# A change to a kernel

A Trainium2 kernel in Tile. Each change is traced through the code before it is run; then its result is given, and at the end why.

## The kernel

This version passes the check below.

~~~python
from contextlib import ExitStack
import numpy as np
import concourse.bass as bass
import concourse.tile as tile
from concourse import mybir
from concourse._compat import with_exitstack
F32 = mybir.dt.float32
BF16 = mybir.dt.bfloat16
AF = mybir.ActivationFunctionType
ALU = mybir.AluOpType
AX = mybir.AxisListType
P = 128
MAGIC = 12582912.0
BIG = 3.0e38
FRONT_STEPS = 28
@with_exitstack
def adaln_ffn_kernel(ctx: ExitStack, tc: tile.TileContext, t: dict, out: bass.AP):
    nc = tc.nc
    x = t["x"]
    B, S, C = x.shape
    J = S // P
    KC = C // P
    FF = t["w1T"].shape[1]
    KF = FF // P
    NF = FF // 512
    NE = t["We"].shape[0]
    NBLK = 8
    BS = S // NBLK
    TAPS = t["cond"].shape[0]
    PAD = TAPS - 1
    assert B * NBLK == P and P % BS == 0 and J * P == S
    x_v = x.rearrange("b (j p) c -> b p j c", p=P)
    out_v = out.rearrange("b (j p) c -> b p j c", p=P)
    const = ctx.enter_context(tc.tile_pool(name="const", bufs=1))
    big = ctx.enter_context(tc.tile_pool(name="big", bufs=2))
    xp = ctx.enter_context(tc.tile_pool(name="xp", bufs=3))
    small = ctx.enter_context(tc.tile_pool(name="small", bufs=4))
    dram = ctx.enter_context(tc.tile_pool(name="dram", bufs=1, space=bass.MemoryType.DRAM))
    ps_mm = ctx.enter_context(tc.tile_pool(name="ps_mm", bufs=3, space=bass.MemoryType.PSUM))
    ps_e = ctx.enter_context(tc.tile_pool(name="ps_e", bufs=2, space=bass.MemoryType.PSUM))
    ps_o = ctx.enter_context(tc.tile_pool(name="ps_o", bufs=1, space=bass.MemoryType.PSUM))
    ps_t = ctx.enter_context(tc.tile_pool(name="ps_t", bufs=2, space=bass.MemoryType.PSUM))
    def psum(pool, shape, dtype=F32):
        return pool.tile(shape, dtype, name="acc_ps", tag="ps")
    ident = const.tile([P, P], F32, name="ident")
    nc.sync.dma_start(out=ident, in_=t["ident"])
    blk = const.tile([P, t["blk"].shape[1]], F32, name="blk")
    nc.sync.dma_start(out=blk, in_=t["blk"])
    batch_of = const.tile([P, B], F32, name="batch_of")
    nc.sync.dma_start(out=batch_of, in_=t["batch_of"])
    descend = const.tile([P, NE], F32, name="descend")
    nc.sync.dma_start(out=descend, in_=t["descend"])
    ident16 = const.tile([P, P], BF16, name="ident16")
    nc.vector.tensor_copy(ident16, ident)
    ones = const.tile([P, P], F32, name="ones")
    nc.vector.memset(ones, 1.0)
    neg_half = const.tile([P, J], F32, name="neg_half")
    nc.vector.memset(neg_half, -0.5)
    neg_magic = const.tile([P, 1], F32, name="neg_magic")
    nc.vector.memset(neg_magic, -MAGIC)
    gamma = const.tile([P, C], F32, name="gamma")
    beta = const.tile([P, C], F32, name="beta")
    taps = const.tile([P, KC, TAPS], F32, name="taps")
    wr = const.tile([P, KC, NE], F32, name="wr")
    be = const.tile([NE, C], F32, name="be")
    w1q = const.tile([P, KC, FF], BF16, name="w1q")
    w2q = const.tile([P, KC, FF], BF16, name="w2q")
    w3q = const.tile([P, KF, C], BF16, name="w3q")
    wm = [const.tile([P, 1], F32, name=f"wm{i}") for i in range(3)]
    def inv_sqrt(y, a):
        nc.gpsimd.tensor_tensor(y, a, neg_half[: a.shape[0], : a.shape[1]], ALU.pow)
    proj_d = dram.tile([B, C], F32, name="proj_d")
    with tc.tile_pool(name="cond", bufs=1) as cp:
        wk = cp.tile([P, KC, C], F32, name="wk")
        nc.scalar.dma_start(out=wk, in_=t["WkT"].rearrange("(k p) f -> p k f", p=P))
        wo = cp.tile([P, KC, C], F32, name="wo")
        rw = cp.tile([P, C], F32, name="rw")
        query = cp.tile([P, C], F32, name="query")
        nc.scalar.dma_start(out=rw, in_=t["rms_w"].partition_broadcast(P))
        nc.scalar.dma_start(out=query, in_=t["cond"][1].partition_broadcast(P))
        nc.scalar.dma_start(out=wo, in_=t["WoT"].rearrange("(k p) f -> p k f", p=P))
        br_ps = psum(ps_o, [P, C])
        for b in range(B):
            xt = xp.tile([P, J, C], F32, tag="x")
            nc.sync.dma_start(out=xt, in_=x_v[b])
            for j in range(J):
                n = b * J + j
                first = (P // BS) * n
                nc.tensor.matmul(
                    br_ps,
                    lhsT=blk[:, P - first : 2 * P - first],
                    rhs=xt[:, j, :],
                    start=(n == 0),
                    stop=(n == B * J - 1),
                )
        br = cp.tile([P, C], F32, name="br")
        nc.scalar.copy(br, br_ps)
        brT_ps = psum(ps_t, [P, KC, P])
        for k in range(KC):
            nc.tensor.transpose(brT_ps[:, k, :], br[:, bass.ts(k, P)], ident)
        brT = cp.tile([P, KC, P], F32, name="brT")
        nc.vector.tensor_copy(brT, brT_ps)
        keys_ps = psum(ps_mm, [P, C])
        for k in range(KC):
            nc.tensor.matmul(
                keys_ps, lhsT=brT[:, k, :], rhs=wk[:, k, :], start=(k == 0), stop=(k == KC - 1)
            )
        keys = cp.tile([P, C], F32, name="keys")
        kss = small.tile([P, 1], F32, tag="s1")
        nc.scalar.activation(keys, keys_ps, AF.Square, accum_out=kss)
        krms = small.tile([P, 1], F32, tag="s1")
        nc.vector.tensor_scalar(krms, kss, 1.0 / C, 1e-6, ALU.mult, ALU.add)
        kinv = small.tile([P, 1], F32, tag="s1")
        inv_sqrt(kinv, krms)
        keysn = cp.tile([P, C], F32, name="keysn")
        nc.vector.scalar_tensor_tensor(keysn, keys_ps, kinv, rw, ALU.mult, ALU.mult)
        keysq = cp.tile([P, C], F32, name="keysq")
        nc.vector.tensor_tensor(keysq, keysn, query, ALU.mult)
        score = small.tile([P, 1], F32, tag="s1")
        nc.vector.tensor_reduce(score, keysq, AX.X, ALU.add)
        row_ps = psum(ps_t, [1, P])
        nc.tensor.matmul(row_ps, lhsT=score, rhs=ident, start=True, stop=True)
        row = cp.tile([1, B, NBLK], F32, name="row")
        nc.vector.tensor_copy(row.rearrange("o b n -> o (b n)"), row_ps)
        rmax = cp.tile([1, B, 1], F32, name="rmax")
        nc.vector.tensor_reduce(rmax, row, AX.X, ALU.max)
        rsub = cp.tile([1, B, NBLK], F32, name="rsub")
        nc.vector.tensor_tensor(rsub, row, rmax.broadcast_to([1, B, NBLK]), ALU.subtract)
        rexp = cp.tile([1, B, NBLK], F32, name="rexp")
        nc.scalar.activation(rexp, rsub, AF.Exp)
        rsum = cp.tile([1, B, 1], F32, name="rsum")
        nc.vector.tensor_reduce(rsum, rexp, AX.X, ALU.add)
        rinv = cp.tile([1, B, 1], F32, name="rinv")
        nc.vector.reciprocal(rinv, rsum)
        attn = cp.tile([1, B, NBLK], F32, name="attn")
        nc.vector.tensor_tensor(attn, rexp, rinv.broadcast_to([1, B, NBLK]), ALU.mult)
        col_ps = psum(ps_t, [P, 1])
        nc.tensor.matmul(
            col_ps, lhsT=attn.rearrange("o b n -> o (b n)"), rhs=ones[0:1, 0:1], start=True, stop=True
        )
        col = small.tile([P, 1], F32, tag="s1")
        nc.vector.tensor_copy(col, col_ps)
        amat = cp.tile([P, B], F32, name="amat")
        nc.vector.tensor_scalar(amat, batch_of, col, None, ALU.mult)
        att_ps = psum(ps_t, [P, KC, B])
        for k in range(KC):
            nc.tensor.matmul(
                att_ps[:, k, :], lhsT=br[:, bass.ts(k, P)], rhs=amat, start=True, stop=True
            )
        att = cp.tile([P, KC, B], F32, name="att")
        nc.vector.tensor_copy(att, att_ps)
        proj_ps = psum(ps_mm, [B, C])
        for k in range(KC):
            nc.tensor.matmul(
                proj_ps, lhsT=att[:, k, :], rhs=wo[:, k, :], start=(k == 0), stop=(k == KC - 1)
            )
        proj = cp.tile([B, C], F32, name="proj")
        nc.vector.tensor_copy(proj, proj_ps)
        nc.sync.dma_start(out=proj_d, in_=proj)
    CH = 4
    for i, (src, wq) in enumerate((("w1T", w1q), ("w2T", w2q), ("w3T", w3q))):
        width = (t[src].shape[0] // P) * t[src].shape[1]
        cw = width // CH
        st = big.tile([P, width], F32, tag="big")
        kk = t[src].shape[0] // P // CH
        for c in range(CH):
            nc.gpsimd.dma_start(
                out=st[:, bass.ts(c, cw)].rearrange("p (k f) -> p k f", k=kk),
                in_=t[src][c * kk * P : (c + 1) * kk * P, :].rearrange("(k p) f -> p k f", p=P),
            )
        part = small.tile([P, CH], F32, tag="part")
        for c in range(CH):
            nc.vector.tensor_reduce(
                part[:, c : c + 1], st[:, bass.ts(c, cw)], AX.X, ALU.add, apply_absolute_value=True
            )
        tot_ps = psum(ps_t, [P, CH])
        nc.tensor.matmul(tot_ps, lhsT=ones, rhs=part, start=True, stop=True)
        tot = small.tile([P, 1], F32, tag="s1")
        nc.vector.tensor_reduce(tot, tot_ps, AX.X, ALU.add)
        nc.vector.tensor_scalar(wm[i], tot, 1.0 / (P * width), 1e-5, ALU.mult, ALU.max)
        wscale = small.tile([P, 1], F32, tag="s1")
        nc.vector.reciprocal(wscale, wm[i])
        wq_f = wq.rearrange("p k f -> p (k f)")
        for c in range(CH):
            s = st[:, bass.ts(c, cw)]
            nc.vector.tensor_scalar(s, s, wscale, 1.0, ALU.mult, ALU.min)
            nc.vector.tensor_scalar(s, s, -1.0, MAGIC, ALU.max, ALU.add)
            nc.scalar.activation(wq_f[:, bass.ts(c, cw)], s, AF.Identity, bias=neg_magic)
    nc.sync.dma_start(out=gamma, in_=t["ln_g"].partition_broadcast(P))
    nc.sync.dma_start(out=beta, in_=t["ln_b"].partition_broadcast(P))
    nc.sync.dma_start(out=taps, in_=t["condT"].rearrange("(k p) n -> p k n", p=P))
    nc.sync.dma_start(out=wr, in_=t["Wr"].rearrange("(k p) e -> p k e", p=P))
    nc.sync.dma_start(out=be, in_=t["be"])
    we = []
    EH = NE // 2
    for hf in range(2):
        w = big.tile([P, EH, KC, C], F32, tag="big")
        for e in range(EH):
            nc.gpsimd.dma_start(
                out=w[:, e], in_=t["We"][hf * EH + e].rearrange("(k p) f -> p k f", p=P)
            )
        we += [w[:, e] for e in range(EH)]
    wide = ctx.enter_context(tc.tile_pool(name="wide", bufs=2))
    one = ctx.enter_context(tc.tile_pool(name="one", bufs=1))
    def quant_scale(ss, mx, width, n):
        ms = small.tile([P, n], F32, tag=f"ms{n}")
        nc.gpsimd.tensor_scalar(ms, ss, 1.0 / width, 1e-6, ALU.mult, ALU.add)
        r = small.tile([P, n], F32, tag=f"r{n}")
        inv_sqrt(r, ms)
        am = small.tile([P, n], F32, tag=f"am{n}")
        nc.vector.tensor_tensor(am, mx, r, ALU.mult)
        dq = small.tile([P, n], F32, tag=f"dq{n}")
        nc.vector.tensor_scalar(dq, am, 1e-5, 1.0 / 127.0, ALU.max, ALU.mult)
        iq = small.tile([P, n], F32, tag=f"iq{n}")
        nc.vector.reciprocal(iq, dq)
        sc = small.tile([P, n], F32, tag=f"sc{n}")
        nc.vector.tensor_tensor(sc, iq, r, ALU.mult)
        return sc, dq
    rows = [{} for _ in range(B)]
    def ffn(b):
        row = rows[b]
        xt = row["x"] = xp.tile([P, J, C], F32, tag="x", name="xt")
        nc.sync.dma_start(out=xt, in_=x_v[b])
        pb = one.tile([P, C], F32, tag="pb")
        nc.sync.dma_start(out=pb, in_=proj_d[b].partition_broadcast(P))
        y = wide.tile([P, J, C], F32, tag="y")
        st = small.tile([P, J, 6], F32, tag="bn")
        mv = small.tile([P, J, 2], F32, tag="mv")
        for j in range(J):
            nc.gpsimd.tensor_tensor(y[:, j, :], xt[:, j, :], pb, ALU.add)
            nc.vector.bn_stats(st[:, j, :], y[:, j, :])
            nc.vector.bn_aggr(mv[:, j, :], st[:, j, :])
        ve = small.tile([P, J], F32, tag="ve")
        nc.gpsimd.tensor_scalar(ve, mv[:, :, 1], 1e-6, 1.0, ALU.add, ALU.mult)
        rstd = small.tile([P, J], F32, tag="rstd")
        inv_sqrt(rstd, ve)
        q = wide.tile([P, J, C], BF16, tag="q")
        ss = small.tile([P, J], F32, tag="ss")
        for j in range(J):
            yj = y[:, j, :]
            nc.vector.scalar_tensor_tensor(yj, yj, mv[:, j, 0:1], gamma, ALU.subtract, ALU.mult)
            nc.vector.scalar_tensor_tensor(yj, yj, rstd[:, j : j + 1], beta, ALU.mult, ALU.add)
            nc.scalar.activation(q[:, j, :], yj, AF.Square, accum_out=ss[:, j : j + 1])
        mx = small.tile([P, J], F32, tag="mx")
        nc.vector.tensor_reduce(mx, y, AX.X, ALU.max, apply_absolute_value=True)
        sc, dq = quant_scale(ss, mx, C, J)
        c1 = small.tile([P, J], F32, tag="c1")
        nc.vector.tensor_scalar(c1, dq, wm[0], None, ALU.mult)
        c2 = small.tile([P, J], F32, tag="c2")
        nc.vector.tensor_scalar(c2, dq, wm[1], None, ALU.mult)
        for j in range(J):
            yj = y[:, j, :]
            nc.vector.tensor_scalar(yj, yj, sc[:, j : j + 1], MAGIC, ALU.mult, ALU.add)
        nc.scalar.activation(q, y, AF.Identity, bias=neg_magic)
        yield
        qT_ps = psum(ps_t, [P, KC, S], BF16)
        for k in range(KC):
            for j in range(J):
                nc.tensor.transpose(
                    qT_ps[:, k, bass.ts(j, P)], q[:, j, bass.ts(k, P)], ident16
                )
        qT = wide.tile([P, KC, S], BF16, tag="qT")
        nc.scalar.copy(qT, qT_ps)
        yield
        x1T = row["x1T"] = wide.tile([P, KC, PAD + S], F32, tag="x1T", name="x1T")
        nc.gpsimd.memset(x1T[:, :, 0:PAD], 0.0)
        for j in range(J):
            h = wide.tile([P, FF], F32, tag="h")
            for n in range(NF):
                a_ps = psum(ps_mm, [P, 512])
                for k in range(KC):
                    nc.tensor.matmul(
                        a_ps, lhsT=qT[:, k, bass.ts(j, P)], rhs=w1q[:, k, bass.ts(n, 512)],
                        start=(k == 0), stop=(k == KC - 1),
                    )
                b_ps = psum(ps_mm, [P, 512])
                for k in range(KC):
                    nc.tensor.matmul(
                        b_ps, lhsT=qT[:, k, bass.ts(j, P)], rhs=w2q[:, k, bass.ts(n, 512)],
                        start=(k == 0), stop=(k == KC - 1),
                    )
                g = wide.tile([P, 512], F32, tag="g")
                nc.scalar.activation(g, a_ps, AF.Silu, scale=c1[:, j : j + 1])
                nc.vector.scalar_tensor_tensor(
                    h[:, bass.ts(n, 512)], b_ps, c2[:, j : j + 1], g, ALU.mult, ALU.mult
                )
                if n % 2:
                    yield
            hq = one.tile([P, FF], BF16, tag="hq")
            hss = small.tile([P, 1], F32, tag="hss")
            nc.scalar.activation(hq, h, AF.Square, accum_out=hss)
            hmx = small.tile([P, 1], F32, tag="hmx")
            nc.vector.tensor_reduce(hmx, h, AX.X, ALU.max, apply_absolute_value=True)
            hsc, hdq = quant_scale(hss, hmx, FF, 1)
            c3 = small.tile([P, 1], F32, tag="c3")
            nc.vector.tensor_tensor(c3, hdq, wm[2], ALU.mult)
            nc.vector.tensor_scalar(h, h, hsc, MAGIC, ALU.mult, ALU.add)
            nc.scalar.activation(hq, h, AF.Identity, bias=neg_magic)
            yield
            hqT = one.tile([P, KF, P], BF16, tag="hqT")
            for hf in range(2):
                hT_ps = psum(ps_t, [P, KF // 2, P], BF16)
                for k in range(KF // 2):
                    nc.tensor.transpose(
                        hT_ps[:, k, :], hq[:, bass.ts(hf * (KF // 2) + k, P)], ident16
                    )
                nc.scalar.copy(hqT[:, hf * (KF // 2) : (hf + 1) * (KF // 2), :], hT_ps)
            o_ps = psum(ps_o, [P, C])
            for k in range(KF):
                nc.tensor.matmul(
                    o_ps, lhsT=hqT[:, k, :], rhs=w3q[:, k, :], start=(k == 0), stop=(k == KF - 1)
                )
            xj = xt[:, j, :]
            nc.vector.scalar_tensor_tensor(xj, o_ps, c3, xj, ALU.mult, ALU.add)
            yield
            xT_ps = psum(ps_t, [P, KC, P])
            for k in range(KC):
                nc.tensor.transpose(xT_ps[:, k, :], xj[:, bass.ts(k, P)], ident)
            nc.scalar.copy(x1T[:, :, PAD + j * P : PAD + (j + 1) * P], xT_ps)
    def conv(b):
        row = rows[b]
        x1T = row["x1T"]
        cv = row["cv"] = wide.tile([P, KC, S], F32, tag="cv", name="cv")
        for n in range(TAPS):
            for k in range(KC):
                xs, w = x1T[:, k, n : n + S], taps[:, k, n : n + 1]
                if n == 0:
                    nc.vector.tensor_scalar(cv[:, k, :], xs, w, None, ALU.mult)
                else:
                    nc.vector.scalar_tensor_tensor(
                        cv[:, k, :], xs, w, cv[:, k, :], ALU.mult, ALU.add
                    )
            yield
    full = [P, J, NE]
    desc_b = descend.unsqueeze(1).broadcast_to(full)
    def top(v, n):
        m = small.tile([P, J, 1], F32, tag=f"m{n}")
        nc.vector.tensor_reduce(m, v, AX.X, ALU.max)
        eq = small.tile(full, F32, tag="eq")
        nc.vector.tensor_tensor(eq, v, m.broadcast_to(full), ALU.is_equal)
        nc.vector.tensor_tensor(eq, eq, desc_b, ALU.mult)
        lead = small.tile([P, J, 1], F32, tag="lead")
        nc.vector.tensor_reduce(lead, eq, AX.X, ALU.max)
        sel = small.tile(full, F32, tag=f"sel{n}")
        nc.vector.tensor_tensor(sel, eq, lead.broadcast_to(full), ALU.is_equal)
        return m, sel
    def route(b):
        row = rows[b]
        cv = row["cv"]
        lg_ps = psum(ps_o, [P, J, NE])
        for j in range(J):
            for k in range(KC):
                nc.tensor.matmul(
                    lg_ps[:, j, :], lhsT=cv[:, k, bass.ts(j, P)], rhs=wr[:, k, :],
                    start=(k == 0), stop=(k == KC - 1),
                )
        lg = small.tile(full, F32, tag="lg")
        nc.vector.tensor_copy(lg, lg_ps)
        m1, sel1 = top(lg, 1)
        rest = small.tile(full, F32, tag="rest")
        nc.vector.scalar_tensor_tensor(rest, sel1, -BIG, lg, ALU.mult, ALU.add)
        m2, sel2 = top(rest, 2)
        dm = small.tile([P, J, 1], F32, tag="dm")
        nc.vector.tensor_tensor(dm, m2, m1, ALU.subtract)
        ex = small.tile([P, J, 1], F32, tag="ex")
        nc.scalar.activation(ex, dm, AF.Exp)
        den = small.tile([P, J, 1], F32, tag="den")
        nc.vector.tensor_scalar(den, ex, 1.0, None, ALU.add)
        g1 = small.tile([P, J, 1], F32, tag="g1")
        nc.vector.reciprocal(g1, den)
        g2 = small.tile([P, J, 1], F32, tag="g2")
        nc.vector.tensor_tensor(g2, ex, g1, ALU.mult)
        gate = row["gate"] = small.tile(full, F32, tag="gate", name="gate")
        nc.vector.tensor_tensor(gate, sel1, g1.broadcast_to(full), ALU.mult)
        nc.vector.tensor_tensor(sel2, sel2, g2.broadcast_to(full), ALU.mult)
        nc.vector.tensor_tensor(gate, gate, sel2, ALU.add)
    def experts(b):
        row = rows[b]
        xt, cv, gate = row["x"], row["cv"], row["gate"]
        for j in range(J):
            gT_ps = psum(ps_t, [NE, P])
            nc.tensor.transpose(gT_ps, gate[:, j, :], ident)
            gT = small.tile([NE, P], F32, tag="gT")
            nc.scalar.copy(gT, gT_ps)
            bias_ps = psum(ps_o, [P, C])
            nc.tensor.matmul(bias_ps, lhsT=gT, rhs=be, start=True, stop=True)
            acc = wide.tile([P, C], F32, tag="acc")
            nc.vector.tensor_tensor(acc, bias_ps, xt[:, j, :], ALU.add)
            for e in range(NE):
                e_ps = psum(ps_e, [P, C])
                for k in range(KC):
                    nc.tensor.matmul(
                        e_ps, lhsT=cv[:, k, bass.ts(j, P)], rhs=we[e][:, k, :],
                        start=(k == 0), stop=(k == KC - 1),
                    )
                nc.vector.scalar_tensor_tensor(
                    acc, e_ps, gate[:, j, e : e + 1], acc, ALU.mult, ALU.add
                )
                yield
            nc.sync.dma_start(out=out_v[b][:, j, :], in_=acc)
    def front(b):
        yield from ffn(b)
        yield from conv(b)
        route(b)
    for _ in front(0):
        pass
    for b in range(B):
        ahead = front(b + 1) if b + 1 < B else iter(())
        issued = 0
        for i, _ in enumerate(experts(b)):
            while issued * (J * NE - 1) < (i + 1) * FRONT_STEPS:
                next(ahead, None)
                issued += 1
        for _ in ahead:
            pass
def _constants(b, s, ne):
    p = np.arange(P)
    bs = s // 8
    blk = np.zeros((P, 2 * P), np.float32)
    blk[p, P + p // bs] = 1.0
    batch_of = (p[:, None] // 8 == np.arange(b)[None, :]).astype(np.float32)
    descend = np.broadcast_to(np.arange(ne, 0, -1, dtype=np.float32), (P, ne))
    return {"ident": np.eye(P, dtype=np.float32), "blk": blk, "batch_of": batch_of, "descend": descend}
def kernel(**inputs):
    import concourse.bacc as bacc
    from concourse.bass_utils import run_bass_kernel_spmd
    a = {k: np.asarray(v) for k, v in inputs.items()}
    x, we = a["x"], a["L1_ffn_We"]
    given = {
        "x": x,
        "cond": a["cond_2048"],
        "condT": a["cond_2048"].T,
        "rms_w": a["L0_cond_rms_weight"],
        "WkT": a["L0_cond_Wk"].T,
        "WoT": a["L0_cond_Wo"].T,
        "ln_g": a["L0_cond_ln_gamma"],
        "ln_b": a["L0_cond_ln_beta"],
        "w1T": a["L0_ffn_w1"].T,
        "w2T": a["L0_ffn_w2"].T,
        "w3T": a["L0_ffn_w3"].T,
        "Wr": a["L1_ffn_Wr"],
        "We": we,
        "be": a["L1_ffn_be"],
        **_constants(x.shape[0], x.shape[1], we.shape[0]),
    }
    given = {k: np.ascontiguousarray(v) for k, v in given.items()}
    nc = bacc.Bacc("TRN2", target_bir_lowering=False, num_devices=1)
    t = {
        k: nc.dram_tensor(f"in_{k}", v.shape, mybir.dt.from_np(v.dtype), kind="ExternalInput").ap()
        for k, v in given.items()
    }
    out = nc.dram_tensor("out_0", x.shape, mybir.dt.from_np(x.dtype), kind="ExternalOutput").ap()
    with tile.TileContext(nc) as tc:
        adaln_ffn_kernel(tc, t, out)
    r = run_bass_kernel_spmd(nc, [{f"in_{k}": v for k, v in given.items()}], core_ids=[0])
    return r.results[0]["out_0"]
~~~

## The check

Each version is built for the chip and then run in the instruction-level simulator with its race detector on. The run must end, and the outputs must be finite and agree with the reference within bounds. A version can fail by a data race, a semaphore race, a deadlock, NaN or inf, wrong values, a read of memory that it has not written, or a refusal by the build. The simulator fills memory that was never written with NaN and refuses most reads of bytes that still belong to an earlier tile. Tile gives a tile its slot at its first write; tiles of one tag take their slots in the order in which the code first writes them, while other ready work may be reordered; a deadlock over slots is found when the kernel is built. The race detector takes semaphore waits and drains, with what follows from them, as order. Queue order serves between TensorE's matmuls and transposes, except in the row-tile case below; on another engine it does not order a compute instruction's write after an earlier compute instruction's read, whatever the distance. It also counts as data races, when nothing orders them, two engines on one PSUM bank and 32-partition quadrant, reads included; two matmuls from different row tiles of one tiling mode into one bank and quadrant; and two Pool instructions in which different Q7 cores both read or both write the same 16 partitions, the cores being counted from each operand's start partition. A wait on an engine's compute instruction covers its earlier compute instructions. Most reads of SBUF or PSUM bytes last written under another tensor's name are refused, padding included.

## Change 1, to the kernel above

~~~diff
--- before.py
+++ after.py
@@ -6,13 +6,17 @@
 from concourse._compat import with_exitstack
 F32 = mybir.dt.float32
 BF16 = mybir.dt.bfloat16
+I32 = mybir.dt.int32
+U32 = mybir.dt.uint32
+F8 = mybir.dt.float8e4
+ET = mybir.EngineType
 AF = mybir.ActivationFunctionType
 ALU = mybir.AluOpType
 AX = mybir.AxisListType
 P = 128
 MAGIC = 12582912.0
 BIG = 3.0e38
-FRONT_STEPS = 28
+TOP = 2
 @with_exitstack
 def adaln_ffn_kernel(ctx: ExitStack, tc: tile.TileContext, t: dict, out: bass.AP):
     nc = tc.nc
@@ -30,9 +34,13 @@
     PAD = TAPS - 1
     assert B * NBLK == P and P % BS == 0 and J * P == S
     x_v = x.rearrange("b (j p) c -> b p j c", p=P)
-    out_v = out.rearrange("b (j p) c -> b p j c", p=P)
+    NT = B * S
+    ROW = C + 2
+    GROUP = 4
+    FULL = TOP * NT // P - (NE - 1)
+    NS = TOP * NT // P + NE - 1
+    RS = NT + P
     const = ctx.enter_context(tc.tile_pool(name="const", bufs=1))
-    big = ctx.enter_context(tc.tile_pool(name="big", bufs=2))
     xp = ctx.enter_context(tc.tile_pool(name="xp", bufs=3))
     small = ctx.enter_context(tc.tile_pool(name="small", bufs=4))
     dram = ctx.enter_context(tc.tile_pool(name="dram", bufs=1, space=bass.MemoryType.DRAM))
@@ -50,6 +58,16 @@
     nc.sync.dma_start(out=batch_of, in_=t["batch_of"])
     descend = const.tile([P, NE], F32, name="descend")
     nc.sync.dma_start(out=descend, in_=t["descend"])
+    before = const.tile([P, P], F32, name="before")
+    nc.sync.dma_start(out=before, in_=t["before"])
+    ids = const.tile([P, NT // P], F32, name="ids")
+    nc.sync.dma_start(out=ids, in_=t["ids"])
+    region = const.tile([P, NE], F32, name="region")
+    nc.sync.dma_start(out=region, in_=t["region"])
+    index = const.tile([P, NE], F32, name="index")
+    nc.sync.dma_start(out=index, in_=t["index"])
+    part_no = const.tile([P, 3], F32, name="part_no")
+    nc.sync.dma_start(out=part_no, in_=t["part_no"])
     ident16 = const.tile([P, P], BF16, name="ident16")
     nc.vector.tensor_copy(ident16, ident)
     ones = const.tile([P, P], F32, name="ones")
@@ -62,14 +80,19 @@
     beta = const.tile([P, C], F32, name="beta")
     taps = const.tile([P, KC, TAPS], F32, name="taps")
     wr = const.tile([P, KC, NE], F32, name="wr")
-    be = const.tile([NE, C], F32, name="be")
-    w1q = const.tile([P, KC, FF], BF16, name="w1q")
-    w2q = const.tile([P, KC, FF], BF16, name="w2q")
-    w3q = const.tile([P, KF, C], BF16, name="w3q")
+    w1q = const.tile([P, KC, FF], F8, name="w1q")
+    w2q = const.tile([P, KC, FF], F8, name="w2q")
+    w3q = const.tile([P, KF, C], F8, name="w3q")
     wm = [const.tile([P, 1], F32, name=f"wm{i}") for i in range(3)]
     def inv_sqrt(y, a):
         nc.gpsimd.tensor_tensor(y, a, neg_half[: a.shape[0], : a.shape[1]], ALU.pow)
     proj_d = dram.tile([B, C], F32, name="proj_d")
+    routed = dram.tile([NE * RS + P, ROW], F32, name="routed")
+    empty = const.tile([P, ROW], F32, name="empty")
+    nc.gpsimd.memset(empty, 0.0)
+    nc.gpsimd.tensor_copy(empty[:, C : C + 1], part_no[:, 2:3])
+    nc.scalar.dma_start(out=out[NT : NT + P, :], in_=empty[:, 0:C])
+    nc.scalar.dma_start(out=routed[NE * RS : NE * RS + P, :], in_=empty)
     with tc.tile_pool(name="cond", bufs=1) as cp:
         wk = cp.tile([P, KC, C], F32, name="wk")
         nc.scalar.dma_start(out=wk, in_=t["WkT"].rearrange("(k p) f -> p k f", p=P))
@@ -157,6 +180,7 @@
         proj = cp.tile([B, C], F32, name="proj")
         nc.vector.tensor_copy(proj, proj_ps)
         nc.sync.dma_start(out=proj_d, in_=proj)
+    big = tc.alloc_tile_pool(name="big", bufs=2)
     CH = 4
     for i, (src, wq) in enumerate((("w1T", w1q), ("w2T", w2q), ("w3T", w3q))):
         width = (t[src].shape[0] // P) * t[src].shape[1]
@@ -185,21 +209,16 @@
             s = st[:, bass.ts(c, cw)]
             nc.vector.tensor_scalar(s, s, wscale, 1.0, ALU.mult, ALU.min)
             nc.vector.tensor_scalar(s, s, -1.0, MAGIC, ALU.max, ALU.add)
-            nc.scalar.activation(wq_f[:, bass.ts(c, cw)], s, AF.Identity, bias=neg_magic)
+            nc.scalar.activation(wq_f[:, bass.ts(c, cw)], s, AF.Identity, bias=neg_magic, saturate=False)
     nc.sync.dma_start(out=gamma, in_=t["ln_g"].partition_broadcast(P))
     nc.sync.dma_start(out=beta, in_=t["ln_b"].partition_broadcast(P))
     nc.sync.dma_start(out=taps, in_=t["condT"].rearrange("(k p) n -> p k n", p=P))
     nc.sync.dma_start(out=wr, in_=t["Wr"].rearrange("(k p) e -> p k e", p=P))
-    nc.sync.dma_start(out=be, in_=t["be"])
-    we = []
-    EH = NE // 2
-    for hf in range(2):
-        w = big.tile([P, EH, KC, C], F32, tag="big")
-        for e in range(EH):
-            nc.gpsimd.dma_start(
-                out=w[:, e], in_=t["We"][hf * EH + e].rearrange("(k p) f -> p k f", p=P)
-            )
-        we += [w[:, e] for e in range(EH)]
+    big.release()
+    last = ctx.enter_context(tc.tile_pool(name="last", bufs=1))
+    we = last.tile([P, NE, KC, C], F32, name="we")
+    for e in range(NE):
+        nc.gpsimd.dma_start(out=we[:, e], in_=t["We"][e].rearrange("(k p) f -> p k f", p=P))
     wide = ctx.enter_context(tc.tile_pool(name="wide", bufs=2))
     one = ctx.enter_context(tc.tile_pool(name="one", bufs=1))
     def quant_scale(ss, mx, width, n):
@@ -312,6 +331,7 @@
                 )
             xj = xt[:, j, :]
             nc.vector.scalar_tensor_tensor(xj, o_ps, c3, xj, ALU.mult, ALU.add)
+            nc.sync.dma_start(out=out[bass.ts(b * J + j, P), :], in_=xj)
             yield
             xT_ps = psum(ps_t, [P, KC, P])
             for k in range(KC):
@@ -333,17 +353,17 @@
             yield
     full = [P, J, NE]
     desc_b = descend.unsqueeze(1).broadcast_to(full)
-    def top(v, n):
-        m = small.tile([P, J, 1], F32, tag=f"m{n}")
+    def top(v, sel):
+        m = small.tile([P, J, 1], F32, tag="m")
         nc.vector.tensor_reduce(m, v, AX.X, ALU.max)
         eq = small.tile(full, F32, tag="eq")
         nc.vector.tensor_tensor(eq, v, m.broadcast_to(full), ALU.is_equal)
         nc.vector.tensor_tensor(eq, eq, desc_b, ALU.mult)
         lead = small.tile([P, J, 1], F32, tag="lead")
         nc.vector.tensor_reduce(lead, eq, AX.X, ALU.max)
-        sel = small.tile(full, F32, tag=f"sel{n}")
         nc.vector.tensor_tensor(sel, eq, lead.broadcast_to(full), ALU.is_equal)
-        return m, sel
+        return m
+    state = {"next": region, "full": None, "listed": None}
     def route(b):
         row = rows[b]
         cv = row["cv"]
@@ -356,63 +376,235 @@
                 )
         lg = small.tile(full, F32, tag="lg")
         nc.vector.tensor_copy(lg, lg_ps)
-        m1, sel1 = top(lg, 1)
+        sel = small.tile([P, TOP, J, NE], F32, tag="sel")
+        m1 = top(lg, sel[:, 0])
         rest = small.tile(full, F32, tag="rest")
-        nc.vector.scalar_tensor_tensor(rest, sel1, -BIG, lg, ALU.mult, ALU.add)
-        m2, sel2 = top(rest, 2)
+        nc.vector.scalar_tensor_tensor(rest, sel[:, 0], -BIG, lg, ALU.mult, ALU.add)
+        m2 = top(rest, sel[:, 1])
         dm = small.tile([P, J, 1], F32, tag="dm")
-        nc.vector.tensor_tensor(dm, m2, m1, ALU.subtract)
-        ex = small.tile([P, J, 1], F32, tag="ex")
-        nc.scalar.activation(ex, dm, AF.Exp)
-        den = small.tile([P, J, 1], F32, tag="den")
-        nc.vector.tensor_scalar(den, ex, 1.0, None, ALU.add)
-        g1 = small.tile([P, J, 1], F32, tag="g1")
-        nc.vector.reciprocal(g1, den)
-        g2 = small.tile([P, J, 1], F32, tag="g2")
-        nc.vector.tensor_tensor(g2, ex, g1, ALU.mult)
-        gate = row["gate"] = small.tile(full, F32, tag="gate", name="gate")
-        nc.vector.tensor_tensor(gate, sel1, g1.broadcast_to(full), ALU.mult)
-        nc.vector.tensor_tensor(sel2, sel2, g2.broadcast_to(full), ALU.mult)
-        nc.vector.tensor_tensor(gate, gate, sel2, ALU.add)
-    def experts(b):
-        row = rows[b]
-        xt, cv, gate = row["x"], row["cv"], row["gate"]
-        for j in range(J):
-            gT_ps = psum(ps_t, [NE, P])
-            nc.tensor.transpose(gT_ps, gate[:, j, :], ident)
-            gT = small.tile([NE, P], F32, tag="gT")
-            nc.scalar.copy(gT, gT_ps)
-            bias_ps = psum(ps_o, [P, C])
-            nc.tensor.matmul(bias_ps, lhsT=gT, rhs=be, start=True, stop=True)
-            acc = wide.tile([P, C], F32, tag="acc")
-            nc.vector.tensor_tensor(acc, bias_ps, xt[:, j, :], ALU.add)
+        nc.vector.tensor_tensor(dm, m1, m2, ALU.subtract)
+        th = small.tile([P, J], F32, tag="th")
+        nc.scalar.activation(th, dm.rearrange("p j o -> p (j o)"), AF.Tanh, scale=0.5)
+        gate = small.tile([P, TOP, J], F32, tag="gate")
+        nc.vector.tensor_scalar(gate[:, 0], th, 0.5, 0.5, ALU.mult, ALU.add)
+        nc.vector.tensor_scalar(gate[:, 1], th, -0.5, 0.5, ALU.mult, ALU.add)
+        yield
+        picked = small.tile(full, F32, tag="picked")
+        nc.vector.tensor_tensor(picked, sel[:, 0], sel[:, 1], ALU.add)
+        rk_ps = psum(ps_o, [P, J + 1, NE])
+        for j in range(J):
+            for i in range(j):
+                nc.tensor.matmul(rk_ps[:, j, :], lhsT=ones, rhs=picked[:, i, :], start=(i == 0), stop=False)
+            nc.tensor.matmul(rk_ps[:, j, :], lhsT=before, rhs=picked[:, j, :], start=(j == 0), stop=True)
+        for j in range(J):
+            nc.tensor.matmul(rk_ps[:, J, :], lhsT=ones, rhs=picked[:, j, :], start=(j == 0), stop=(j == J - 1))
+        base = state["next"]
+        at = small.tile(full, F32, tag="at")
+        nc.vector.tensor_tensor(at, rk_ps[:, 0:J, :], base.unsqueeze(1).broadcast_to(full), ALU.add)
+        nxt = state["next"] = small.tile([P, NE], F32, tag="next", name="nxt")
+        nc.vector.tensor_tensor(nxt, rk_ps[:, J, :], base, ALU.add)
+        both = [P, TOP, J, NE]
+        nc.vector.tensor_tensor(sel, sel, at.unsqueeze(1).broadcast_to(both), ALU.mult)
+        slot = small.tile([P, TOP, J], U32, tag="slot")
+        with nc.allow_low_precision(reason="whole numbers below 2**24"):
+            nc.vector.tensor_reduce(slot, sel, AX.X, ALU.add)
+        yield
+        for j in range(J):
+            n = b * J + j
+            cT_ps = psum(ps_t, [P, C])
+            for k in range(KC):
+                nc.tensor.transpose(cT_ps[:, bass.ts(k, P)], cv[:, k, bass.ts(j, P)], ident)
+            pay = wide.tile([P, TOP, ROW], F32, tag="pay")
+            for i in range(TOP):
+                nc.scalar.activation(pay[:, i, 0:C], cT_ps, AF.Identity, scale=gate[:, i, j : j + 1])
+            nc.gpsimd.tensor_copy(pay[:, :, C], ids[:, n : n + 1].broadcast_to([P, TOP]))
+            nc.gpsimd.tensor_copy(pay[:, :, C + 1], gate[:, :, j])
+            for i in range(TOP):
+                nc.gpsimd.indirect_dma_start(
+                    out=routed[:, :], out_offset=bass.IndirectOffsetOnAxis(ap=slot[:, i, j : j + 1], axis=0),
+                    in_=pay[:, i, :], in_offset=None,
+                )
+            yield
+    tabp = ctx.enter_context(tc.tile_pool(name="tabp", bufs=1))
+    table = const.tile([P, 3], F32, name="table")
+    nc.vector.memset(table, 0.0)
+    def append(n, first):
+        end = tabp.tile([P, NE], F32, tag="t_end", bufs=2)
+        start = state["listed"]
+        if start is None:
+            start = tabp.tile([P, 1], F32, tag="t_zero")
+            nc.vector.memset(start, 0.0)
+        one_c = ones[:, 0:NE]
+        nc.vector.tensor_tensor_scan(end, one_c, n, start, ALU.mult, ALU.add)
+        beg = tabp.tile([P, NE], F32, tag="t_beg")
+        nc.vector.tensor_tensor(beg, end, n, ALU.subtract)
+        state["listed"] = end[:, NE - 1 : NE]
+        gt = tabp.tile([P, NE], F32, tag="t_gt")
+        nc.vector.tensor_scalar(gt, end, part_no[:, 0:1], None, ALU.is_gt)
+        hit = tabp.tile([P, NE], F32, tag="t_hit")
+        nc.vector.scalar_tensor_tensor(hit, beg, part_no[:, 0:1], gt, ALU.is_le, ALU.mult)
+        off = tabp.tile([P, NE], F32, tag="t_off")
+        nc.vector.scalar_tensor_tensor(off, beg, -float(P), first, ALU.mult, ALU.add)
+        nc.vector.tensor_scalar(off, off, part_no[:, 1:2], None, ALU.add)
+        new = tabp.tile([P, 3], F32, tag="t_new")
+        hit3 = tabp.tile([P, 3, NE], F32, tag="t_hit3")
+        nc.vector.tensor_tensor(hit3[:, 0], hit, off, ALU.mult)
+        nc.vector.tensor_tensor(hit3[:, 1], hit, index, ALU.mult)
+        nc.vector.tensor_copy(hit3[:, 2], hit)
+        nc.vector.tensor_reduce(new, hit3, AX.X, ALU.add)
+        nc.vector.tensor_tensor(table, table, new, ALU.add)
+    def update(g):
+        filled = tabp.tile([P, NE], F32, tag="t_filled")
+        nc.vector.tensor_tensor(filled, state["next"], region, ALU.subtract)
+        if g == B // GROUP - 1:
+            behind_u = tabp.tile([P, NE], U32, tag="t_behind")
+            nc.vector.tensor_scalar(behind_u, state["next"], part_no[:, 0:1], None, ALU.add)
+        low = tabp.tile([P, NE], F32, tag="t_low")
+        nc.vector.tensor_scalar(low, filled, 1.0 / P, -0.5 + 0.5 / P, ALU.mult, ALU.add)
+        nc.vector.tensor_scalar(low, low, MAGIC, None, ALU.add)
+        tiles = tabp.tile([P, NE], F32, tag="t_tiles", bufs=2)
+        nc.vector.tensor_scalar(tiles, low, -MAGIC, None, ALU.add)
+        n, first = tiles, region
+        if state["full"] is not None:
+            n = tabp.tile([P, NE], F32, tag="t_n")
+            nc.vector.tensor_tensor(n, tiles, state["full"], ALU.subtract)
+            first = tabp.tile([P, NE], F32, tag="t_first")
+            nc.vector.scalar_tensor_tensor(first, state["full"], float(P), region, ALU.mult, ALU.add)
+        append(n, first)
+        state["full"] = tiles
+        final = g == B // GROUP - 1
+        if final:
             for e in range(NE):
-                e_ps = psum(ps_e, [P, C])
-                for k in range(KC):
-                    nc.tensor.matmul(
-                        e_ps, lhsT=cv[:, k, bass.ts(j, P)], rhs=we[e][:, k, :],
-                        start=(k == 0), stop=(k == KC - 1),
-                    )
-                nc.vector.scalar_tensor_tensor(
-                    acc, e_ps, gate[:, j, e : e + 1], acc, ALU.mult, ALU.add
-                )
-                yield
-            nc.sync.dma_start(out=out_v[b][:, j, :], in_=acc)
-    def front(b):
-        yield from ffn(b)
+                nc.gpsimd.indirect_dma_start(
+                    out=routed[:, :], out_offset=bass.IndirectOffsetOnAxis(ap=behind_u[:, e : e + 1], axis=0),
+                    in_=empty[:, :], in_offset=None,
+                )
+            some = tabp.tile([P, NE], F32, tag="t_some")
+            nc.vector.tensor_scalar(some, filled, 1.0 / P, None, ALU.mult)
+            nc.vector.tensor_tensor(some, some, tiles, ALU.is_gt)
+            first = tabp.tile([P, NE], F32, tag="t_first")
+            nc.vector.scalar_tensor_tensor(first, tiles, float(P), region, ALU.mult, ALU.add)
+            append(some, first)
+            none = tabp.tile([P, 1], F32, tag="t_none")
+            nc.vector.tensor_scalar(none, table[:, 2:3], -1.0, 1.0, ALU.mult, ALU.add)
+            nc.vector.scalar_tensor_tensor(
+                table[:, 0:1], none, float(NE * RS), table[:, 0:1], ALU.mult, ALU.add
+            )
+        rhs = tabp.tile([P, 2, NS], F32, tag="t_rhs")
+        for i in range(2):
+            nc.vector.tensor_scalar(rhs[:, i, :], ident[:, 0:NS], table[:, i : i + 1], None, ALU.mult)
+        sp_ps = psum(ps_o, [P, 2, NS])
+        nc.tensor.matmul(
+            sp_ps.rearrange("p a s -> p (a s)"), lhsT=ones, rhs=rhs.rearrange("p a s -> p (a s)"),
+            start=True, stop=True,
+        )
+        tab = const.tile([P, 2, NS], I32, name=f"tab{g}")
+        nc.vector.tensor_copy(tab, sp_ps)
+        return tab
+    def experts(s0, s1, tab):
+        why = "the table holds rows and experts of its own making"
+        got = {}
+        def load(s):
+            xg = wide.tile([P, ROW], F32, tag="xg", bufs=3, name="xg")
+            oi = small.tile([P, 1], U32, tag="oi", name="oi")
+            r = nc.values_load(
+                tab[0:1, 0, s : s + 1], engines=[ET.SP], min_val=0, max_val=NE * RS,
+                skip_runtime_bounds_check_because=why,
+            )
+            nc.sync.dma_start(out=xg, in_=routed[bass.ds(r, P), :])
+            nc.gpsimd.tensor_copy(oi, xg[:, C : C + 1])
+            e = nc.values_load(
+                tab[0:1, 1, s : s + 1], engines=[ET.SP], min_val=0, max_val=NE - 1,
+                skip_runtime_bounds_check_because=why,
+            )
+            bias = wide.tile([P, C], F32, tag="bias", name="bias")
+            nc.sync.dma_start(
+                out=bias, in_=t["be"][bass.ds(e, 1), :].rearrange("o c -> (o c)").partition_broadcast(P)
+            )
+            got[s] = [xg, oi, bias]
+        def turn(s):
+            xg = got[s][0]
+            xT_ps = psum(ps_t, [P, KC, P])
+            for k in range(KC):
+                nc.tensor.transpose(xT_ps[:, k, :], xg[:, bass.ts(k, P)], ident)
+            xT = wide.tile([P, KC, P], F32, tag="xT", name="xT")
+            nc.scalar.copy(xT, xT_ps)
+            got[s].append(xT)
+        load(s0)
+        if s0 + 1 < s1:
+            load(s0 + 1)
+        turn(s0)
+        yield
+        for s in range(s0, s1):
+            if s + 2 < s1:
+                load(s + 2)
+            if s + 1 < s1:
+                turn(s + 1)
+            yield
+            xg, oi, bias, xT = got.pop(s)
+            e = nc.values_load(
+                tab[0:1, 1, s : s + 1], engines=[ET.PE], min_val=0, max_val=NE - 1,
+                skip_runtime_bounds_check_because=why,
+            )
+            e_ps = psum(ps_e, [P, C])
+            for k in range(KC):
+                nc.tensor.matmul(
+                    e_ps, lhsT=xT[:, k, :], rhs=we[:, bass.ds(e, 1), k, :].rearrange("p o f -> p (o f)"),
+                    start=(k == 0), stop=(k == KC - 1),
+                )
+                if k == 1:
+                    yield
+            ye = wide.tile([P, C], F32, tag="ye")
+            nc.vector.scalar_tensor_tensor(
+                ye, bias, xg[:, C + 1 : C + 2], e_ps, ALU.mult, ALU.add
+            )
+            nc.gpsimd.indirect_dma_start(
+                out=out[:, :], out_offset=bass.IndirectOffsetOnAxis(ap=oi[:, 0:1], axis=0),
+                in_=ye[:, :], in_offset=None, compute_op=ALU.add,
+            )
+            yield
+    def behind(b):
         yield from conv(b)
-        route(b)
-    for _ in front(0):
+        yield from route(b)
+    def pauses(s0, s1):
+        return 1 + 3 * (s1 - s0)
+    def together(streams):
+        todo = [[0, n, it] for n, it in streams]
+        while todo:
+            t = min(todo, key=lambda t: t[0] / t[1])
+            t[0] += 1
+            if next(t[2], StopIteration) is StopIteration:
+                todo.remove(t)
+    def part(it, n):
+        for _ in range(n):
+            if next(it, StopIteration) is StopIteration:
+                return
+            yield
+    moe, left, done = None, 0, 0
+    FFN_STEPS, BEHIND_STEPS = 10 + 2, TAPS + 4
+    for b in range(B + 1):
+        streams = []
+        if b < B:
+            streams.append((FFN_STEPS, ffn(b)))
+        if b > 0:
+            streams.append((BEHIND_STEPS, behind(b - 1)))
+        if moe is not None:
+            rest = GROUP - (b - 1) % GROUP
+            n = -(-left // rest)
+            left -= n
+            streams.append((n, part(moe, n)))
+        together(streams)
+        if b > 0 and b % GROUP == 0:
+            g = b // GROUP - 1
+            if moe is not None:
+                for _ in moe:
+                    pass
+            tab = update(g)
+            s1 = NS if b == B else TOP * S * b // P - (NE - 1)
+            moe, left = experts(done, s1, tab), pauses(done, s1)
+            done = s1
+    for _ in moe:
         pass
-    for b in range(B):
-        ahead = front(b + 1) if b + 1 < B else iter(())
-        issued = 0
-        for i, _ in enumerate(experts(b)):
-            while issued * (J * NE - 1) < (i + 1) * FRONT_STEPS:
-                next(ahead, None)
-                issued += 1
-        for _ in ahead:
-            pass
 def _constants(b, s, ne):
     p = np.arange(P)
     bs = s // 8
@@ -420,7 +612,18 @@
     blk[p, P + p // bs] = 1.0
     batch_of = (p[:, None] // 8 == np.arange(b)[None, :]).astype(np.float32)
     descend = np.broadcast_to(np.arange(ne, 0, -1, dtype=np.float32), (P, ne))
-    return {"ident": np.eye(P, dtype=np.float32), "blk": blk, "batch_of": batch_of, "descend": descend}
+    e = np.broadcast_to(np.arange(ne, dtype=np.float32), (P, ne))
+    return {
+        "ident": np.eye(P, dtype=np.float32),
+        "blk": blk,
+        "batch_of": batch_of,
+        "descend": descend,
+        "before": (p[:, None] < p[None, :]).astype(np.float32),
+        "ids": (np.arange(b * s // P)[None, :] * P + p[:, None]).astype(np.float32),
+        "region": e * (b * s + P),
+        "index": e,
+        "part_no": np.stack([p, P * p, b * s + p], 1).astype(np.float32),
+    }
 def kernel(**inputs):
     import concourse.bacc as bacc
     from concourse.bass_utils import run_bass_kernel_spmd
@@ -449,8 +652,11 @@
         k: nc.dram_tensor(f"in_{k}", v.shape, mybir.dt.from_np(v.dtype), kind="ExternalInput").ap()
         for k, v in given.items()
     }
-    out = nc.dram_tensor("out_0", x.shape, mybir.dt.from_np(x.dtype), kind="ExternalOutput").ap()
+    n = x.shape[0] * x.shape[1]
+    out = nc.dram_tensor(
+        "out_0", (n + P, x.shape[2]), mybir.dt.from_np(x.dtype), kind="ExternalOutput"
+    ).ap()
     with tile.TileContext(nc) as tc:
         adaln_ffn_kernel(tc, t, out)
     r = run_bass_kernel_spmd(nc, [{f"in_{k}": v for k, v in given.items()}], core_ids=[0])
-    return r.results[0]["out_0"]
+    return r.results[0]["out_0"][:n].reshape(x.shape)
~~~

### Trace

1. Hunks in order.
 - Dtypes, `TOP = 2`, and `NT, ROW, GROUP, FULL, NS, RS` are added.
 - Five constants are loaded: `before, ids, region, index, part_no`.
 - `w1q/w2q/w3q` become F8. DRAM `routed` and SBUF `empty` are new.
 - `big` moves after `cond` and is released before `last` (`we`).
 - `ffn` stores `xj` to `out`.
 - `route` yields gates, ranks and slots, and scatters `pay` rows.
 - `append`/`update` build `tab{g}`; `experts` runs over slots, with registers and an accumulating scatter.
 - The driver interleaves streams. `out` gains P rows, cut off on return.

2. Sizes. `B * NBLK == P` gives B=16. `BEHIND_STEPS = TAPS + 4` against 2+J yields in `route` gives J=2, S=256. `10 + 2` against 2+J(NF/2+2) gives NF=4, FF=2048. The shapes of the tag `big` suit C=512, KC=4, NE=8. TAPS is not printed. Then NT=4096, RS=4224, NE·RS=33792, NS=71 and ROW=514.

3. Does SBUF hold it? Slots rounded to 32 B, TAPS=4.
 - const: weights 24576, gamma and beta 4096, `empty` 2080, four `tab` 2304, the rest 3520; 36576.
 - xp 12288; `we` 65536.
 - wide: y 4096, q 2048, qT 2048, x1T 4160, h 8192, g 2048, cv 4096, pay 4128, bias 2048, xT 2048, ye 2048; 36960, twice 73920. `xg` 3·2080=6240.
 - one 10240. small: 39 tags, 1536 B a set, four sets 6144. tabp 1216.
 - Total 212160 of about 212,800. With TAPS=17 it rises by 224+384 to 212768. It fits on these shapes, narrowly.
 `big` (64 KiB) is released before `last` opens, so the two do not add.

4. PSUM. Pools stay 3+2+1+2=8 banks. New shapes: `rk_ps` 96 B, `sp_ps` 568 B, `cT_ps` 2048 B; each is within one bank. Could one tag `ps` be held across a yield and block another stream? `rk_ps`, `sp_ps` and `cT_ps` are read before their next yield; only `e_ps` spans one, alone in `ps_e`. Groups in `rk_ps` run one after another: j=0 opens and closes; j=1 opens with `ones` (`i == 0`), closes with `before`; then the total. A later start clears bits, not data, so finished columns survive, as the Trainium skill says of `first_mm`.

5. Operands. Ternary values are exact in fp8. The skill does not say whether a bf16 stationary may meet an fp8 moving operand; no printed line refuses it. `ye` has one PSUM input (`e_ps`), and `at` has one (`rk_ps`). Pool instructions touch only SBUF (`ids`, `gate`, `xg`). Cast to U32 of `slot` sits inside `allow_low_precision`. Accumulating and indirect DMAs issue from gpsimd, as the skill requires for accumulation.

6. Routing maths. `before[q,p] = q<p` gives the strict rank; adding `base` (initially e·RS) gives a unique row per expert. `sel*at` reduced over NE picks one slot. Gates: 0.5+0.5·tanh((m1−m2)/2) is the sigmoid, the two-way softmax. Experts are linear, so scaling `cv` by the gate and adding bias·gate equals the old sum; the residual is the stored `xj`.

7. Table. Floor: filled=128k gives k−0.496, rounded to k; 128k+127 gives k+0.496, rounded to k. Full tiles after b batches are at least 4b−7: s1 = 9, 25, 41, then 71. Group 0 runs slots 0..8, all appended by then. Next starts where `listed` ended. The final call appends partial tiles, at most 64+7=71. Unused slots get row 33792 from `none`, whose rows were written from `empty`. `off = first + 128(p − beg)` is exact in fp32.

8. Are unwritten rows of `routed` read? A partial tile reads up to 127 rows beyond `next`. `behind_u = next + p` writes 128 rows there before the final `tab`, within RS. Padding rows carry target NT+p, consecutive p and hence unique in one DMA; gate 0 and payload 0 add zero to rows `NT : NT + P`, which are initialised. A real token appears once per expert, so no index repeats in one accumulate.

9. Slots in `experts`. `xg` has 3: s, s+1, s+2 live together. `oi` has 4. `bias` has only 2, while `load(s + 2)` precedes the reader `ye(s)` in code. Does that hang? Slot 2's bias waits for `ye(0)`. That needs bias(0), xg(0), xT(0) and PE's register, all earlier or independent of bias(2). `turn(s+1)` needs xg(1), loaded already. FFN loads behind it may be reordered when ready, so no cycle appears; only prefetch is lost. `xT` needs two and has two.

10. Table tags. `t_end` bufs 2: the second final append reuses the slot of the end before last, already read as `start`. `t_first` bufs 1: its first holder is last read in `append`. `tiles` bufs 2 holds old and new. `next` with 4 covers `base` and `nxt`. `cv`, `x1T` with 2 cover batch b and b−1.

11. Driver. Slots 0..8 give `pauses` = 28, split 7,7,7,7; later 49 splits 13,12,12,12; no zero divisor. `behind(b-1)` ends before `update`, so `state["next"]` is complete. `t` inside `together` is local and `t["be"]` keeps the dict.

12. DRAM order. `routed` is a pool tile: scatter, load and padding scatter overlap in access, so waits are placed. `out` is an argument: plain stores of `xj`, then read-modify-write adds, and two adds may hit one token. The skill warns that an accumulate needs the earlier DMA's semaphore. Tile records RAW/WAR/WAW and places the waits; whether an argument tensor is included is not shown on the page, so this stays the main risk, without a printed line that breaks it.

13. Weighing. No certain fault was found. Ranked risks: order on `out` (a race), the thin SBUF margin or fp8 mixing (a build refusal), then slot waits. The riskiest new access is the `compute_op=ALU.add` scatter into `out`; Tile's dependency tracking on `out=out[:, :]` is what must close it, with unique `oi` closing the within-DMA part. The version is expected to pass.

Verdict before the run: it passes the check (chance of passing: 69 in 100).

### Result

The version passed the check.

## Why change 1 passed

A near version deadlocked:

~~~text
DeadlockException: Deadlock detected!
Tile count_6940 (needed by I-6941, InstMemset from kernel.py::480) is waiting for a slot of tag 't_count' of pool 'tabp' (bufs=1); all of that tag's slots are held by count_4597.
Tile xt_6384 (needed by I-6385, InstDMACopy from kernel.py::240) is waiting for a slot of tag 'x' of pool 'xp' (bufs=3); all of that tag's slots are held by xt_4625, xt_5232, xt_5808.
Tile tiles_4591 (needed by I-4592, InstTensorScalarPtr from kernel.py::472) is waiting for a slot of tag 't_tiles' of pool 'tabp' (bufs=1); all of that tag's slots are held by tiles_2474.
[cut]
~~~

From that version to this one (the hunks that bear on the fault; 6 others are left out):

~~~diff
--- before.py
+++ after.py
@@ -425,8 +427,8 @@
             yield
     tabp = ctx.enter_context(tc.tile_pool(name="tabp", bufs=1))
-    table = const.tile([P, 4], F32, name="table")
+    table = const.tile([P, 3], F32, name="table")
     nc.vector.memset(table, 0.0)
-    def append(n, first, count):
-        end = tabp.tile([P, NE], F32, tag="t_end")
+    def append(n, first):
+        end = tabp.tile([P, NE], F32, tag="t_end", bufs=2)
         start = state["listed"]
         if start is None:
@@ -445,29 +447,21 @@
         nc.vector.scalar_tensor_tensor(off, beg, -float(P), first, ALU.mult, ALU.add)
         nc.vector.tensor_scalar(off, off, part_no[:, 1:2], None, ALU.add)
-        new = tabp.tile([P, 4], F32, tag="t_new")
-        hit4 = tabp.tile([P, 4, NE], F32, tag="t_hit4")
-        nc.vector.tensor_tensor(hit4[:, 0], hit, off, ALU.mult)
-        nc.vector.tensor_tensor(hit4[:, 1], hit, index, ALU.mult)
-        nc.vector.tensor_copy(hit4[:, 2], hit)
-        nc.vector.tensor_tensor(hit4[:, 3], hit, count, ALU.mult)
-        nc.vector.tensor_reduce(new, hit4, AX.X, ALU.add)
+        new = tabp.tile([P, 3], F32, tag="t_new")
+        hit3 = tabp.tile([P, 3, NE], F32, tag="t_hit3")
+        nc.vector.tensor_tensor(hit3[:, 0], hit, off, ALU.mult)
+        nc.vector.tensor_tensor(hit3[:, 1], hit, index, ALU.mult)
+        nc.vector.tensor_copy(hit3[:, 2], hit)
+        nc.vector.tensor_reduce(new, hit3, AX.X, ALU.add)
         nc.vector.tensor_tensor(table, table, new, ALU.add)
-    def spread(cols):
-        rhs = tabp.tile([P, len(cols), NS], F32, tag=f"t_rhs{len(cols)}")
-        for i, c in enumerate(cols):
-            nc.vector.tensor_scalar(rhs[:, i, :], ident[:, 0:NS], table[:, c : c + 1], None, ALU.mult)
-        sp_ps = psum(ps_o, [P, len(cols), NS])
-        nc.tensor.matmul(
-            sp_ps.rearrange("p a s -> p (a s)"), lhsT=ones, rhs=rhs.rearrange("p a s -> p (a s)"),
-            start=True, stop=True,
-        )
-        return sp_ps
     def update(g):
         filled = tabp.tile([P, NE], F32, tag="t_filled")
         nc.vector.tensor_tensor(filled, state["next"], region, ALU.subtract)
+        if g == B // GROUP - 1:
+            behind_u = tabp.tile([P, NE], U32, tag="t_behind")
+            nc.vector.tensor_scalar(behind_u, state["next"], part_no[:, 0:1], None, ALU.add)
         low = tabp.tile([P, NE], F32, tag="t_low")
         nc.vector.tensor_scalar(low, filled, 1.0 / P, -0.5 + 0.5 / P, ALU.mult, ALU.add)
         nc.vector.tensor_scalar(low, low, MAGIC, None, ALU.add)
-        tiles = tabp.tile([P, NE], F32, tag="t_tiles")
+        tiles = tabp.tile([P, NE], F32, tag="t_tiles", bufs=2)
         nc.vector.tensor_scalar(tiles, low, -MAGIC, None, ALU.add)
         n, first = tiles, region
@@ -477,41 +471,36 @@
             first = tabp.tile([P, NE], F32, tag="t_first")
             nc.vector.scalar_tensor_tensor(first, state["full"], float(P), region, ALU.mult, ALU.add)
-        count = tabp.tile([P, NE], F32, tag="t_count")
-        nc.vector.memset(count, float(P))
-        append(n, first, count)
+        append(n, first)
         state["full"] = tiles
         final = g == B // GROUP - 1
         if final:
-            rest = tabp.tile([P, NE], F32, tag="t_rest")
-            nc.vector.scalar_tensor_tensor(rest, tiles, -float(P), filled, ALU.mult, ALU.add)
+            for e in range(NE):
+                nc.gpsimd.indirect_dma_start(
+                    out=routed[:, :], out_offset=bass.IndirectOffsetOnAxis(ap=behind_u[:, e : e + 1], axis=0),
+                    in_=empty[:, :], in_offset=None,
+                )
             some = tabp.tile([P, NE], F32, tag="t_some")
-            nc.vector.tensor_scalar(some, rest, 0.5, None, ALU.is_gt)
+            nc.vector.tensor_scalar(some, filled, 1.0 / P, None, ALU.mult)
+            nc.vector.tensor_tensor(some, some, tiles, ALU.is_gt)
             first = tabp.tile([P, NE], F32, tag="t_first")
             nc.vector.scalar_tensor_tensor(first, tiles, float(P), region, ALU.mult, ALU.add)
-            append(some, first, rest)
-        sp_ps = spread(range(4) if final else range(2))
+            append(some, first)
+            none = tabp.tile([P, 1], F32, tag="t_none")
+            nc.vector.tensor_scalar(none, table[:, 2:3], -1.0, 1.0, ALU.mult, ALU.add)
+            nc.vector.scalar_tensor_tensor(
+                table[:, 0:1], none, float(NE * RS), table[:, 0:1], ALU.mult, ALU.add
+            )
+        rhs = tabp.tile([P, 2, NS], F32, tag="t_rhs")
+        for i in range(2):
+            nc.vector.tensor_scalar(rhs[:, i, :], ident[:, 0:NS], table[:, i : i + 1], None, ALU.mult)
+        sp_ps = psum(ps_o, [P, 2, NS])
+        nc.tensor.matmul(
+            sp_ps.rearrange("p a s -> p (a s)"), lhsT=ones, rhs=rhs.rearrange("p a s -> p (a s)"),
+            start=True, stop=True,
+        )
         tab = const.tile([P, 2, NS], I32, name=f"tab{g}")
-        nc.vector.tensor_copy(tab, sp_ps[:, 0:2, :])
-        if not final:
-            return {"tab": tab}
-        tail = tabp.tile([P, 4, NTAIL], F32, tag="t_tail")
-        nc.vector.tensor_copy(tail, sp_ps[:, :, FULL:NS])
-        row0 = tabp.tile([P, 1], F32, tag="t_row0")
-        nc.vector.tensor_copy(row0, sp_ps[:, 0, 0:1])
-        none = tabp.tile([P, NTAIL], F32, tag="t_none")
-        nc.vector.tensor_scalar(none, tail[:, 2], -1.0, 1.0, ALU.mult, ALU.add)
-        pick = tabp.tile([P, NTAIL], F32, tag="t_pick")
-        nc.vector.tensor_scalar(pick, tail[:, 3], -1.0, 0.0, ALU.add, ALU.max)
-        nc.vector.tensor_scalar(pick, pick, part_no[:, 0:1], None, ALU.min)
-        nc.vector.tensor_tensor(pick, pick, tail[:, 0], ALU.add)
-        gi = const.tile([P, NTAIL], U32, name="gi")
-        nc.vector.scalar_tensor_tensor(gi, none, row0, pick, ALU.mult, ALU.add)
-        over = tabp.tile([P, NTAIL], F32, tag="t_over")
-        nc.vector.tensor_scalar(over, tail[:, 3], part_no[:, 0:1], None, ALU.is_le)
-        spare = const.tile([P, NTAIL], F32, name="spare")
-        nc.vector.tensor_scalar(spare, over, part_no[:, 2:3], None, ALU.mult)
-        return {"tab": tab, "gi": gi, "spare": spare}
-    def experts(s0, s1, known):
-        tab = known["tab"]
+        nc.vector.tensor_copy(tab, sp_ps)
+        return tab
+    def experts(s0, s1, tab):
         why = "the table holds rows and experts of its own making"
         got = {}
~~~

The easiest place to break is a table tile that outlives its `update`. In `update(1)` the new `tiles` is written, then `nc.vector.tensor_tensor(n, tiles, state["full"], ALU.subtract)` reads new and old together, and `t_first` reads the old one again. With one slot, the new write waits for the old tile's release, while the `tensor_tensor` that reads the old tile depends on that write: a cycle. The deciding rule, from the message, is that a tile waits until a slot of its tag is freed.

`tag="t_tiles", bufs=2` breaks the cycle. The near version had one slot, and its message says so: `tiles_4591` waits while `tiles_2474` holds `t_tiles`. `count_4597` is read in an `append` fed by that stuck `tiles`, so `count_6940` waits behind it; `xt_6384` is likely downstream too.

`t_end` has the same form: the scan writes the new `end` and reads the previous one through `start`. It too went from one slot to `bufs=2`; that one slot of it would block by itself is likely.

Two slots suffice for both tags, as each tile is last read before the second-next is written. `t_count` is gone.

The trace in hindsight. Step 10 decided it: "`tiles` bufs 2 holds old and new", and the same for `t_end`. Step 9 rightly finds that bias(2) waits only on `ye(0)`, which needs nothing later.

Step 2 is false in "`10 + 2` against 2+J(NF/2+2) gives NF=4": with J=2 and NF=4 the expression is 10, not 12. NF is at most 4 because `hT_ps` must fit one bank.

C=512 and NE=8 in step 2, and both TAPS values in step 3, rest on unprinted shapes; the sums 212160 (TAPS=4) and 212768 (TAPS=17) are right for them. The run settles the doubts on space, on fp8 weights beside bf16 (step 5) and on order over `out` (step 12), for the build and simulator only; a chip is not run.

To carry over. When state kept in a Python dict carries a pool tile into the next call, check whether an instruction there reads the old tile and also first-writes the new tile or depends on that write; if so, the tag needs at least two slots.
